# A change to a kernel

A Trainium2 kernel in raw Bass. Each change is traced through the code before it is run; then its result is given, and at the end why.

## The inputs

From the reference program:

~~~python
kernel_name = 'mk_seq_postln_d4_jaxref_r8_6b11e8'
~~~

The reference program's inputs, by name, type and shape:

~~~text
L0_attn_x: float32 [4, 512, 128]
L0_attn_time_decay: float32 [128, 1]
L0_attn_time_first: float32 [128, 1]
L0_attn_time_mix: float32 [1, 1, 128]
L0_attn_Wk: float32 [128, 128]
L0_attn_Wv: float32 [128, 128]
L0_attn_Wr: float32 [128, 128]
L0_attn_Wo: float32 [128, 128]
L0_ffn_W: float32 [8, 128, 128]
L0_ffn_b: float32 [8, 128]
L0_ffn_logits: float32 [8]
L0_ffn_u: float32 [8]
L1_attn_Wq: float32 [8, 8]
L1_attn_Wk: float32 [8, 8]
L1_attn_Wv: float32 [8, 8]
L1_attn_W_out: float32 [128, 128]
L1_attn_b_out: float32 [128]
L1_ffn_gate_w: float32 [8, 128]
L1_ffn_gate_b: float32 [8]
L1_ffn_w1: float32 [8, 128, 176]
L1_ffn_b1: float32 [8, 176]
L1_ffn_w3: float32 [8, 128, 176]
L1_ffn_b3: float32 [8, 176]
L1_ffn_w2: float32 [8, 176, 128]
L1_ffn_b2: float32 [8, 128]
L1_ffn_sw1: float32 [128, 176]
L1_ffn_sb1: float32 [176]
L1_ffn_sw3: float32 [128, 176]
L1_ffn_sb3: float32 [176]
L1_ffn_sw2: float32 [176, 128]
L1_ffn_sb2: float32 [128]
L2_attn_wq: float32 [128, 128]
L2_attn_wk: float32 [128, 128]
L2_attn_wv: float32 [128, 128]
L2_attn_wo: float32 [128, 128]
L2_ffn_ln1_w: float32 [128]
L2_ffn_ln2_w: float32 [128]
L2_ffn_wqkv: float32 [192, 128]
L2_ffn_wo: float32 [128, 128]
L2_ffn_gate_w: float32 [8, 128]
L2_ffn_w13: float32 [8, 512, 128]
L2_ffn_w2: float32 [8, 128, 256]
L3_attn_Wq: float32 [128, 128]
L3_attn_bq: float32 [128]
L3_attn_Wk: float32 [128, 32]
L3_attn_bk: float32 [32]
L3_attn_Wv: float32 [128, 32]
L3_attn_bv: float32 [32]
L3_attn_Wo: float32 [128, 128]
L3_attn_bo: float32 [128]
L3_attn_slopes: float32 [16]
L3_ffn_ln1_g: float32 [128]
L3_ffn_ln1_b: float32 [128]
L3_ffn_w1: float32 [512, 128]
L3_ffn_b1: float32 [512]
L3_ffn_ln2_g: float32 [512]
L3_ffn_ln2_b: float32 [512]
L3_ffn_w2: float32 [128, 512]
L3_ffn_b2: float32 [128]
~~~

## The kernel

This version passes the check below. Parts that the changes do not touch are left out, as marked.

~~~python
from contextlib import ExitStack
import numpy as np
import concourse.bass as bass
from concourse import mybir
F32 = mybir.dt.float32
BF16 = mybir.dt.bfloat16
ALU = mybir.AluOpType
ACT = mybir.ActivationFunctionType
AX_X = mybir.AxisListType.X
AX_XY = mybir.AxisListType.XY
P = 128
NB = 4
T = 512
NT = T // P
H = 16
HD = P // H
GH = 4
NG = H // GH
PARTS = 3
STACK = HD * PARTS * PARTS
ALIBI = 2 * PARTS
ROWS_SHIFT = P - PARTS
VW = 32
E = 8
NGATE = 9
MASKED = -1.0e30
LN_EPS = 1e-5
(L0_MIX, L0_LINEAR, L1_ATTN, L1_MOE, L2_ATTN, L2_GQA, L2_MOE, L3_ATTN, L3_FFN) = range(9)
LAST = L3_FFN
NORMS = {L0_MIX: ("ln",), L0_LINEAR: ("ln",), L1_ATTN: ("ln",), L1_MOE: ("ln",), L2_ATTN: ("ln", "rms"),
         L2_GQA: ("rms",), L2_MOE: ("ln",), L3_ATTN: ("ln", "ln"), L3_FFN: ("ln",)}
NORM_BASE = [sum(NB * len(NORMS[q]) for q in range(p)) for p in range(9)]
LAYERS = [
    dict(phase=L1_ATTN, kv=H, scale=P ** -0.5, causal=False, rope=None, alibi=False),
    dict(phase=L2_ATTN, kv=H, scale=HD ** -0.5, causal=True, rope=0, alibi=False),
    dict(phase=L2_GQA, kv=NG, scale=HD ** -0.5, causal=True, rope=1, alibi=False),
    dict(phase=L3_ATTN, kv=NG, scale=1.0, causal=True, rope=None, alibi=True),
]
PREP_USES = [5 if c["rope"] is not None else 3 for c in LAYERS]
PREP_BASE = [sum(NB * n for n in PREP_USES[:i]) for i in range(4)]
UNITS = NB * NG
MOE_CHUNKS = {L1_MOE: 13, L2_MOE: 16}
MOE_BASE = {L1_MOE: 0, L2_MOE: NB * 13}
W_COLS, _at = {}, 0
# ... lines 45 to 50 left out
W_TOTAL = _at
C_COLS, _at = {}, 0
for _n, _w in [("decay", 1), ("first", 1), ("mix", 1), ("ln1_w", 1), ("ln2_w", 1), ("bq", 1), ("bk", 1),
               ("f_ln1_g", 1), ("f_ln1_b", 1), ("f_ln2_g", 4), ("f_ln2_b", 4), ("m_b1", 13), ("m_b3", 13)]:
    C_COLS[_n] = (_at, _at + _w)
    _at += _w
C_TOTAL = _at
R_COLS, _at = {}, 0
for _n, _w in [("logits", E), ("u", E), ("l0_b", E * P), ("gate_b", E), ("b_out", P), ("bv", 32), ("bo", P),
               ("f_b1", T), ("f_b2", P)]:
    R_COLS[_n] = (_at, _at + _w)
    _at += _w
R_TOTAL = _at
def post_index(p, b):
    return b * 2 + p if p <= L0_LINEAR else b + NB * p
def norm_index(p, b):
    return b * 2 + p if p <= L0_LINEAR else b * len(NORMS[p]) + NORM_BASE[p]
def for_blocks(eng, body):
    body(0)
    with eng.Fori(1, NB) as b:
        body(b)
def at_least(eng, sem, count):
    if isinstance(count, int) and count <= 0:
        return
    eng.wait_ge(sem, count)
def build(nc, d):
    ctx = ExitStack()
    with ctx:
        def sb(name, shape, dt=F32):
            return ctx.enter_context(nc.sbuf_tensor(name, shape, dt))
        def sem(name):
            return ctx.enter_context(nc.semaphore(name))
        bank = [ctx.enter_context(nc.psum_tensor(f"bank{i}", [P, T], F32)) for i in range(8)]
        X = sb("X", [P, NB * T])
        X1buf = sb("X1", [P, NB * (T + 1)])
        X1 = X1buf[:, 0:NB * T]
        XTP = X1buf[:, :].rearrange("p (b t) -> p b t", b=NB)
        XT = sb("XT", [P, NB * T])
        XTS = sb("XTS", [P, T])
        WC = sb("WC", [P, W_TOTAL])
        CC = sb("CC", [P, C_TOTAL])
        RC = sb("RC", [P, R_TOTAL])
# ... lines 93 to 96 left out
        WSEL = sb("WSEL", [P, P])
        BSEL = sb("BSEL", [P, P])
# ... lines 99 to 101 left out
        MW2 = sb("MW2", [P, 16, P])
        MB2 = sb("MB2", [NGATE, P])
        SEL = sb("SEL", [P, 16, P], BF16)
        RWT = sb("RWT", [P, NB * T], BF16)
        RW9 = sb("RW9", [NGATE, NB * T])
        RWB = sb("RWB", [NGATE, T])
        FW1 = sb("FW1", [P, T])
        FW2 = sb("FW2", [P, 4, P])
        QS = sb("QS", [P, H, T], BF16)
        KS = sb("KS", [P, H, T], BF16)
        PQ = sb("PQ", [P, PARTS, T], BF16)
        PK = sb("PK", [P, PARTS, T], BF16)
        QF = sb("QF", [P, T])
        KF = sb("KF", [P, T])
        RA = sb("RA", [P, 2, T])
        SA = sb("RB", [P, 2, T + 1])
        RB = SA[:, :, 0:T]
        W0 = RA[:, :, :].rearrange("p a (n d) -> p (a n) d", d=P)
        VST = sb("VST", [P, NT, P])
        VA = sb("VA", [P, NT, H, VW])
        PT = [sb(f"PT{i}", [P, GH, T]) for i in range(2)]
        M = [sb(f"M{i}", [P, NT * GH]) for i in range(2)]
        MR = sb("MR", [P, NT * GH])
        MS = [sb(f"MS{i}", [P, NT, PARTS, GH], BF16) for i in range(2)]
        MSB = [sb(f"MSB{i}", [PARTS * GH, T], BF16) for i in range(2)]
        OT = sb("OT", [P, T])
        OR = sb("OR", [P, NT * GH])
        AO = sb("AO", [P, NT, P])
        AOT = sb("AOT", [P, T])
# ... lines 131 to 134 left out
        YB = sb("YB", [P, NT, P])
        N1 = sb("N1", [P, NT, P])
        N2 = sb("N2", [P, NT, P])
        ST = sb("ST", [P, NT, 6])
        MV = sb("MV", [P, NT, 2])
        MS2 = sb("MS2", [P, NT])
        VE = sb("VE", [P, NT])
        RSTD = sb("RSTD", [P, NT])
# ... lines 143 to 145 left out
        GL = sb("GL", [P, NB * NT, E])
        GE = sb("GE", [P, NB * NT, E])
        GB = sb("GB", [P, NB * NT, E])
        GR = sb("GR", [P, NB * NT, E])
        GO = sb("GO", [P, NB * NT, E])
        GM = sb("GM", [P, NB * NT])
        GW = sb("GW", [P, NB * NT, NGATE])
        GWR = sb("GWR", [P, NB * NT, NGATE])
        GWP = sb("GWP", [P, NB * NT, PARTS, NGATE], BF16)
        rev = sb("rev", [P, E])
        sel0 = sb("sel0", [P, 12, E])
        A1 = [PT[0][:, 0, :], PT[0][:, 1, :]]
        U1 = [PT[0][:, 2, :], PT[0][:, 3, :]]
        S1 = [PT[1][:, 0, :], PT[1][:, 1, :]]
        H1 = [PT[1][:, 2, :], PT[1][:, 3, :]]
        XM0, XM, KM, KE = (PT[0][:, i, :] for i in range(4))
        SG, KV, RWKV = (PT[1][:, i, :] for i in range(3))
        cols0 = sb("cols0", [P, 4])
        HG = PT[0]
        HT2 = PT[1]
        FST = sb("FST", [P, NT, 6])
        qa = sb("qa", [P, 2, 8])
        ones = sb("ones", [P, P])
        qt0 = YB[:, :, :].rearrange("p a b -> p (a b)")
        ld_x, ld_0, ld_w, ld_1, ld_m1, ld_m2, ld_f = (sem("load_" + n) for n in
                                                      ("x", "l0", "weights", "l1", "moe1", "moe2", "ffn"))
        pool_const = sem("pool_const")
# ... lines 173 to 192 left out
        scr_q = nc.dram_tensor("scr_q", [H * STACK * T], BF16, kind="Internal").ap().tensor
        scr_k = nc.dram_tensor("scr_k", [H * STACK * T], BF16, kind="Internal").ap().tensor
        def wc(name):
            return WC[:, W_COLS[name][0]:W_COLS[name][1]]
        def cc(name, i=0, rows=P):
            return CC[0:rows, C_COLS[name][0] + i:C_COLS[name][0] + i + 1]
        def rc(name):
            return RC[:, R_COLS[name][0]:R_COLS[name][1]]
        def blk(t, b):
            return t[:, b * T:(b + 1) * T] if isinstance(b, int) else t[:, bass.ds(b * T, T)]
        def tiles(ap, n=NT):
            return ap.rearrange("p (a b) -> p a b", a=n)
        Y = bank[6]
        block = ctx.enter_context(nc.Block())
        NEXT_BIAS = {L0_MIX: lambda: BSEL[:, :], L0_LINEAR: lambda: rc("b_out"), L2_MOE: lambda: rc("bo"),
                     L3_ATTN: lambda: rc("f_b2")}
        def attn_weights(L):
            return [(WQKV1[:, 0, :], None, WQKV1[:, 1, :], None, WQKV1[:, 2, :], wc("l1_out")),
                    (wc("l2_q"), wc("l2_qs"), wc("l2_k"), wc("l2_ks"), wc("l2_v"), wc("l2_o")),
                    (wc("g_q"), wc("g_qs"), wc("g_k"), wc("g_ks"), wc("g_v"), wc("g_o")),
                    (wc("l3_q"), None, wc("l3_k"), None, wc("l3_v"), wc("l3_o"))][L]
        def prep_uses(L):
            return ["q", "qs", "k", "ks", "v"] if LAYERS[L]["rope"] is not None else ["q", "k", "v"]
        def prep_places(L):
            if LAYERS[L]["rope"] is not None:
                return {(0, 0): 0, (0, 2): 1, (1, 0): 2, (1, 2): 3, (2, 0): 4}
            return {(0, 0): 0, (0, 2): 1, (2, 0): 2}
        def U(L, b, g):
            return (b + NB * L) * NG + g
        def half(L, b, g):
            return (b + NB * L) * 2 + g // 2
        def sequence(L, unit, Fori):
            unit(0, 0, ahead=(0, 2))
            with Fori(0, NB - 1) as b:
                unit(b, 1, ahead=(b, 3), prep=b + 1)
                unit(b, 2, ahead=(b + 1, 0))
                unit(b, 3, ahead=(b + 1, 1))
                unit(b + 1, 0, ahead=(b + 1, 2), end=b)
            unit(NB - 1, 1, ahead=(NB - 1, 3))
            unit(NB - 1, 2)
            unit(NB - 1, 3)
        def q_from(L, t):
            return t * P if LAYERS[L]["causal"] else 0
        def k_to(L, t):
            return (t + 1) * P if LAYERS[L]["causal"] else T
        def kv_slot(L, g, j):
            return g if LAYERS[L]["kv"] == NG else g * GH + j
        @block.sync
        def _(sp):
# ... lines 242 to 259 left out
            sp.dma_start(MW3[:, 0:13 * P], d["m1_w3"]).then_inc(ld_m1, 16)
            sp.dma_start(MW2[:, 0:13, :], d["m1_w2"]).then_inc(ld_m1, 16)
            sp.dma_start(MB2[:, :], d["m1_b2"]).then_inc(ld_m1, 16)
            sp.dma_start(FW1[:, :], d["f_w1"]).then_inc(ld_f, 16)
            sp.dma_start(FW2[:, :, :], d["f_w2"]).then_inc(ld_f, 16)
            sp.dma_start(slope[:, :], d["slopes"]).then_inc(ld_f, 16)
            def store_parts(L, b):
                B = b + NB * L
# ... lines 268 to 279 left out
            def load_stack(L, b, g):
                u = U(L, b, g)
                at_least(sp, st_ready, (u - 3) * 16)
                sp.dma_start(QS[0:STACK, g * GH:(g + 1) * GH, :],
                             bass.AP(tensor=scr_q, offset=g * GH * STACK * T, ap=[[T, STACK], [STACK * T, GH], [1, T]])
                             ).then_inc(stack_landed[g], 16)
                n = GH if LAYERS[L]["kv"] == H else 1
                sp.dma_start(KS[0:STACK, g * n:(g + 1) * n, :],
                             bass.AP(tensor=scr_k, offset=g * n * STACK * T, ap=[[T, STACK], [STACK * T, n], [1, T]])
                             ).then_inc(stack_landed[g], 16)
            def load_shift(L, b, g):
                at_least(sp, m_evac, U(L, b, g) + 1)
                for i in range(PARTS):
                    sp.dma_start(QS[ROWS_SHIFT + i:ROWS_SHIFT + i + 1, g * GH:(g + 1) * GH, :],
                                 MSB[g % 2][i * GH:(i + 1) * GH, :]).then_inc(shift_landed[g % 2], 16)
# ... lines 295 to 307 left out
                def unit(b, g, ahead=None, prep=None, end=None):
                    if g == 2 and ahead is not None:
                        load_stack(L, b + 1, 1)
                    if g == 3 and ahead is not None:
                        load_stack(L, b + 1, 2)
                    if end is not None:
                        load_stack(L, b, 3)
                    if not (g == 3 and ahead is None):
                        load_shift(L, b + (g + 1) // NG, (g + 1) % NG)
                    if prep is not None:
                        store_parts(L, prep)
                        load_stack(L, prep, 0)
                sequence(L, unit, sp.Fori)
            attention_sp(0)
            attention_sp(1)
            sp.wait_ge(xt_evac, 4 * (L1_MOE + 1))
            sp.dma_start(SEL[:, :, :], d["sel"][1]).then_inc(ld_m2, 16)
            sp.dma_start(MW1[:, :], d["m2_w1"]).then_inc(ld_m2, 16)
            sp.dma_start(MW3[:, :], d["m2_w3"]).then_inc(ld_m2, 16)
            sp.dma_start(MW2[:, :, :], d["m2_w2"]).then_inc(ld_m2, 16)
            attention_sp(2)
            attention_sp(3)
# ... lines 330 to 334 left out
        def _(pool):
            g = nc.gpsimd
            def wait(sem, count):
                at_least(pool, sem, count)
                if not isinstance(count, int):
                    pool.sem_inc(pool_passed, 1)
# ... lines 341 to 356 left out
            def rstd(idx, eps):
                wait(var_ready, idx + 1)
                g.tensor_scalar(VE[:, :], MS2[:, :], eps, 1.0, ALU.add, ALU.mult)
                pool.drain()
                g.tensor_tensor(RSTD[:, :], VE[:, :], neg_half[:, :], ALU.pow).then_inc(rstd_ready, 1)
            def post(p, b):
# ... lines 363 to 373 left out
                if p in NEXT_BIAS:
# ... lines 375 to 377 left out
                    g.tensor_tensor(tiles(blk(X, b)), N1[:, :, :], bias.rearrange("p (a b) -> p a b", a=1).to_broadcast([P, NT, P]),
                                    ALU.add).then_inc(x_saved, 1)
                else:
                    g.tensor_copy(blk(X, b), N1[:, :, :].rearrange("p a b -> p (a b)")).then_inc(x_saved, 1)
# ... lines 382 to 385 left out
            def layer0_pool(b):
                wait(kvr_ready, b)
                xs = XTP[:, b, 0:T] if isinstance(b, int) else XTP[:, bass.ds(b, 1), 0:T].rearrange("p a b -> p (a b)")
                g.tensor_tensor(XM0, xs, cols0[:, 0:1].to_broadcast([P, T]), ALU.mult).then_inc(xm0_ready, 1)
                post(L0_MIX, b)
                post(L0_LINEAR, b)
            for_blocks(pool, layer0_pool)
            def split(src, tmp, parts, n):
                g.tensor_copy(parts[0:n, 0, :], src)
                pool.drain()
                g.tensor_tensor(tmp, src, parts[0:n, 0, :], ALU.subtract)
                pool.drain()
                g.tensor_copy(parts[0:n, 1, :], tmp)
                pool.drain()
                g.tensor_tensor(parts[0:n, 2, :], tmp, parts[0:n, 1, :], ALU.subtract).then_inc(parts_ready, 1)
            def prep_pool(L, b):
                B = b + NB * L
# ... lines 403 to 420 left out
            def place_v(L, b, gg):
                c = LAYERS[L]
                n = GH if c["kv"] == H else 1
                wait(prep_evac, (b + 1) * PREP_USES[L] + PREP_BASE[L])
                wait(pv_done, (U(L, b, gg) - 3) * NT)
                g.tensor_copy(VA[:, :, gg * n:(gg + 1) * n, 0:HD],
                              VST[:, :, gg * n * HD:(gg + 1) * n * HD].rearrange("p t (h e) -> p t h e", e=HD)
                              ).then_inc(v_placed, 1)
# ... lines 429 to 433 left out
                def unit(b, gg, ahead=None, prep=None, end=None):
                    if prep is not None:
                        prep_pool(L, prep)
                    if gg == 2 and ahead is not None:
                        place_v(L, b + 1, 0)
                        place_v(L, b + 1, 1)
                    if gg == 3 and ahead is not None:
                        place_v(L, b + 1, 2)
                    if end is not None:
                        place_v(L, b, 3)
                        post(p, end)
                sequence(L, unit, pool.Fori)
                post(p, NB - 1)
            def moe_pool(p):
                if p == L1_MOE:
                    def body(b):
                        wait(gt_evac, b * 2 + 2)
                        wait(y_ready, b + NB * p)
                        g.tensor_copy(RWB[:, :], blk(RW9, b)).then_inc(rwb_ready, 1)
                        post(p, b)
                    for_blocks(pool, body)
                else:
                    with pool.Fori(0, NB) as b:
                        post(p, b)
# ... lines 458 to 463 left out
            def ffn_pool(b):
                wait(xt_evac, b + NB * LAST - NB + 1)
                wait(fu_ready, b * NT)
                g.tensor_copy(XTS[:, :], blk(XT, b)).then_inc(xts_ready, 1)
                wait(fv_ready, b + 1)
                g.tensor_scalar(VE[:, :], MS2[:, :], LN_EPS, 1.0, ALU.add, ALU.mult)
                pool.drain()
                g.tensor_tensor(RSTD[:, :], VE[:, :], neg_half[:, :], ALU.pow).then_inc(fr_ready, 1)
                post(LAST, b)
            for_blocks(pool, ffn_pool)
        @block.scalar
        def _(act):
            a = nc.scalar
            def xt_out(p, b):
                act.wait_ge(xt_ready, post_index(p, b) + 1)
                dst = XTS[:, :] if p == L0_MIX else blk(XT, b)
                src = (bank[6] if p in (L1_ATTN, L2_ATTN, L2_GQA, L3_ATTN) else bank[7])[:, :]
                if p == L2_ATTN:
                    i = a.activation(dst, src, ACT.Copy, scale=cc("ln1_w"))
                elif p == L2_GQA:
                    i = a.activation(dst, src, ACT.Copy, scale=cc("ln2_w"))
                elif p == L3_ATTN:
                    i = a.activation(dst, src, ACT.Identity, scale=cc("f_ln1_g"), bias=cc("f_ln1_b"))
                else:
                    i = a.activation(dst, src, ACT.Copy)
                i.then_inc(xt_evac, 1)
# ... lines 490 to 499 left out
            a.activation(cols0[:, 2:3], cols0[:, 1:2], ACT.Exp, scale=-1.0)
            a.activation(cols0[:, 3:4], cc("first"), ACT.Exp).then_inc(c0a, 1)
            def layer0_act(b):
                act.wait_ge(km_ready, b + 1)
                a.activation(KE, KM, ACT.Exp).then_inc(ke_ready, 1)
                a.activation(SG, bank[2][:, :], ACT.Sigmoid).then_inc(sg_ready, 1)
                xt_out(L0_MIX, b)
                xt_out(L0_LINEAR, b)
            for_blocks(act, layer0_act)
            def prep_act(L, b, i):
                c = LAYERS[L]
                B = b + NB * L
# ... lines 512 to 531 left out
            def m_out(L, b, g):
                w = U(L, b, g)
                act.wait_ge(mt_ready, w + 1)
                at_least(act, shift_landed[g % 2], half(L, b, g) * 48)
                a.activation(MSB[g % 2][:, :], bank[7][0:PARTS * GH, 0:T // 2].bitcast(BF16), ACT.Copy).then_inc(m_evac, 1)
            def o_out(L, u, g):
                act.wait_ge(pv_done, (u + 1) * NT)
                a.activation(OT[:, :], bank[4 + g % 2][:, :], ACT.Copy).then_inc(o_evac, 1)
            def ao_out(L, b):
                B = b + NB * L
                act.wait_ge(ao_ready, B + 1)
                at_least(act, y_ready, b + NB * LAYERS[L]["phase"])
                a.activation(AOT[:, :], bank[6][:, :], ACT.Copy).then_inc(ao_evac, 1)
            def attention_act(L):
                c = LAYERS[L]
                p = c["phase"]
                for i in range(PREP_USES[L]):
                    prep_act(L, 0, i)
                m_out(L, 0, 0)
                places = prep_places(L)
                def unit(b, g, ahead=None, prep=None, end=None):
                    u = U(L, b, g)
                    for kt in range(NT):
                        q0 = q_from(L, kt)
                        at_least(act, pv_done, u * NT + kt - 1)
                        for j in range(GH):
                            n = u * 16 + kt * GH + j
                            act.wait_ge(st_ready, n + 1)
                            a.activation(PT[kt % 2][:, j, q0:T], bank[2 + j % 2][:, 0:T - q0], ACT.Exp,
                                         scale=c["scale"]).then_inc(exp_done, 1)
                            if prep is not None and j % 2 and (kt, j - 1) in places:
                                prep_act(L, prep, places[(kt, j - 1)])
                            if kt == 0 and j == 3 and not (isinstance(b, int) and b == 0 and g == 0):
                                o_out(L, u - 1, g - 1)
                            if kt == 1 and j == 0 and not (g == 3 and ahead is None):
                                m_out(L, b + (g + 1) // NG, (g + 1) % NG)
                            if end is not None and kt == 2 and j == 1:
                                ao_out(L, end)
                            if end is not None and kt == 3 and j == 3:
                                xt_out(p, end)
                sequence(L, unit, act.Fori)
                o_out(L, U(L, NB - 1, NG - 1), NG - 1)
                ao_out(L, NB - 1)
                xt_out(p, NB - 1)
            def moe_act(p):
                act.wait_ge(gm_ready, 1 if p == L1_MOE else 2)
                a.activation(GE[:, :, :], GL[:, :, :], ACT.Exp).then_inc(ge_ready, 1)
                gi = 0 if p == L1_MOE else 1
                for b in range(NB):
                    act.wait_ge(gt_ready, (gi * NB + b) * 2 + 1)
                    a.activation(blk(RW9, b), bank[6][0:NGATE, :], ACT.Copy).then_inc(gt_evac, 1)
                    act.wait_ge(gt_ready, (gi * NB + b) * 2 + 2)
                    a.activation(blk(RWT, b)[0:PARTS * NGATE, :], bank[7][0:PARTS * NGATE, 0:T // 2].bitcast(BF16), ACT.Copy).then_inc(gt_evac, 1)
                n = MOE_CHUNKS[p]
                def body(b):
                    k0 = b * n + MOE_BASE[p]
                    for c in range(n + 1):
                        if c < n:
                            act.wait_ge(ab_ready, k0 + c + 1)
                            if p == L1_MOE:
                                at_least(act, u_ready, k0 + c - 1)
                                a.activation(A1[c % 2], bank[c % 2][:, :], ACT.Identity, bias=cc("m_b1", c)).then_inc(a_evac, 1)
                            else:
                                at_least(act, u_ready, k0 + c - 1)
                                a.activation(A1[c % 2], bank[c % 2][:, :], ACT.Silu).then_inc(a_evac, 1)
                        if c and p == L1_MOE:
                            act.wait_ge(u_ready, k0 + c)
                            at_least(act, h_ready, k0 + c - 2)
                            a.activation(S1[(c - 1) % 2], U1[(c - 1) % 2], ACT.Silu).then_inc(s1_ready, 1)
                    xt_out(p, b)
                for_blocks(act, body)
            attention_act(0)
            moe_act(L1_MOE)
            attention_act(1)
            attention_act(2)
            moe_act(L2_MOE)
            attention_act(3)
            def ffn_act(b):
                for i in range(NT):
                    act.wait_ge(fb_ready, b * NT + i + 1)
                    a.activation(HG[:, i, :], HG[:, i, :], ACT.Gelu).then_inc(fg_ready, 1)
                for c in range(4):
                    act.wait_ge(ft_ready, b * 4 + c + 1)
                    if c == 0:
                        at_least(act, y_ready, b + NB * LAST)
                    a.activation(HT2[:, c, :], bank[2 + c % 2][:, :], ACT.Identity, scale=cc("f_ln2_g", c), bias=cc("f_ln2_b", c)).then_inc(ft_evac, 1)
            for_blocks(act, ffn_act)
        @block.vector
        def _(dve):
            v = nc.vector
            def stats(src):
                for i in range(NT):
                    v.bn_stats(ST[:, i, :], src[:, i, :])
                dve.drain()
                for i in range(NT):
                    v.bn_aggr(MV[:, i, :], ST[:, i, :])
                dve.drain()
            def norm(kind, src, dst, idx, first):
                stats(src)
                if kind == "ln":
                    v.tensor_copy(MS2[:, :], MV[:, :, 1]).then_inc(var_ready, 1)
                else:
                    v.tensor_tensor(MS2[:, :], MV[:, :, 0], MV[:, :, 0], ALU.mult)
                    dve.drain()
                    v.tensor_tensor(MS2[:, :], MS2[:, :], MV[:, :, 1], ALU.add).then_inc(var_ready, 1)
            def scale(kind, src, dst, idx):
                dve.wait_ge(rstd_ready, idx + 1)
                for i in range(NT):
                    if kind == "ln":
                        r = v.tensor_scalar(dst[:, i, :], src[:, i, :], MV[:, i, 0:1], RSTD[:, i:i + 1], ALU.subtract, ALU.mult)
                    else:
                        r = v.tensor_scalar(dst[:, i, :], src[:, i, :], RSTD[:, i:i + 1], None, ALU.mult)
                return r
            def post_sum(p, b):
                pi = post_index(p, b)
                dve.wait_ge(y_ready, pi + 1)
                before = NB * LAST if p == LAST else pi
                at_least(dve, x_saved, before)
                at_least(dve, xt_ready, before)
                if p == LAST:
                    at_least(dve, out_done, b * 16)
                if p == L2_MOE:
                    v.tensor_tensor(YB[:, :, :], tiles(Y[:, :]), tiles(blk(X1, b)), ALU.add).then_inc(y_added, 1)
                    dve.drain()
                    v.tensor_tensor(YB[:, :, :], YB[:, :, :], tiles(blk(X, b)), ALU.add)
                else:
                    v.tensor_tensor(YB[:, :, :], tiles(Y[:, :]), tiles(blk(X, b)), ALU.add).then_inc(y_added, 1)
                dve.drain()
                norm(NORMS[p][0], YB, N1, 0, True)
            def post_norm(p, b):
                n0 = norm_index(p, b)
                if len(NORMS[p]) == 1:
                    scale(NORMS[p][0], YB, N2 if p == L2_GQA else N1, n0).then_inc(normed, 1)
                    return
                scale(NORMS[p][0], YB, N1, n0)
                dve.drain()
                norm(NORMS[p][1], N1, N2, 1, False)
                scale(NORMS[p][1], N1, N2, n0 + 1).then_inc(normed, 1)
# ... lines 670 to 687 left out
            for i in range(E):
# ... lines 689 to 695 left out
                dve.drain()
            v.tensor_scalar(cols0[:, 0:1], cc("mix"), -1.0, 1.0, ALU.mult, ALU.add).then_inc(c0b, 1)
            v.tensor_scalar(zcol[:, :], cc("mix"), 0.0, None, ALU.mult).then_inc(sel_ready, 1)
            dve.drain().then_inc(o_normed, 1)
            dve.wait_ge(c0a, 1)
            dve.wait_ge(ld_x, 48)
            def layer0_dve(b):
                xb = XTP[:, b, 1:T + 1] if isinstance(b, int) else XTP[:, bass.ds(b, 1), 1:T + 1].rearrange("p a b -> p (a b)")
                dve.wait_ge(xm0_ready, b + 1)
                v.scalar_tensor_tensor(XM, xb, cc("mix"), XM0, ALU.mult, ALU.add).then_inc(xm_ready, 1)
                dve.wait_ge(kvr_ready, b + 1)
                v.tensor_scalar(KM, bank[0][:, :], 60.0, None, ALU.min).then_inc(km_ready, 1)
# ... lines 708 to 729 left out
            def prep_dve(L, b, i):
                c = LAYERS[L]
                B = b + NB * L
# ... lines 733 to 735 left out
                if what == "v":
                    if c["alibi"]:
                        dve.wait_ge(proj_ready, base + i + 1)
                        at_least(dve, v_placed, B * NG)
                        v.tensor_tensor(VST[:, :, 0:nk], tiles(bank[6][:, :])[:, :, 0:nk],
                                        rc("bv").rearrange("p (a b) -> p a b", a=1).to_broadcast([P, NT, nk]), ALU.add).then_inc(prep_evac, 1)
                elif c["rope"] is not None:
                    n, k = (P, 0) if what[0] == "q" else (nk, 1)
# ... lines 744 to 748 left out
            def reduce(L, b, g, i):
                w = U(L, b, g)
                kl = k_to(L, i // GH)
                dve.wait_ge(s_ready, w * 16 + i + 1)
                v.tensor_reduce(M[g % 2][:, i:i + 1], bank[i % 2][:, 0:kl], AX_X, ALU.max, negate=True).then_inc(max_done, 1)
            def shift(L, b, g):
                w = U(L, b, g)
# ... lines 756 to 767 left out
            def o_norm(L, b, g, u):
                dve.wait_ge(ot_ready, u + 1)
                o = bank[7][:, :].rearrange("p (t j e) -> p t j e", t=NT, j=GH)
                r = OR[:, :].rearrange("p (t j e) -> p t j e", t=NT, j=GH)
                v.reciprocal(r, o[:, :, :, HD:HD + 1])
                dve.drain()
                v.tensor_tensor(AO[:, :, g * 32:(g + 1) * 32].rearrange("p t (j e) -> p t j e", j=GH), o[:, :, :, 0:HD],
                                r.to_broadcast([P, NT, GH, HD]), ALU.mult).then_inc(o_normed, 1)
# ... lines 776 to 807 left out
            def top(src, onehot, tmp, keep):
                bc = lambda t: t.rearrange("p (a b) -> p a b", b=1).to_broadcast([P, NB * NT, E])
                v.tensor_reduce(GM[:, :], src, AX_X, ALU.max)
                dve.drain()
                v.tensor_tensor(tmp, src, bc(GM[:, :]), ALU.is_ge)
                dve.drain()
                v.tensor_tensor(tmp, tmp, rev[:, :].rearrange("p (a b) -> p a b", a=1).to_broadcast([P, NB * NT, E]), ALU.mult)
                dve.drain()
                v.tensor_reduce(GM[:, :], tmp, AX_X, ALU.max)
                dve.drain()
                v.tensor_tensor(onehot, tmp, bc(GM[:, :]), ALU.is_equal)
                dve.drain()
            def gates(p):
                gi = 0 if p == L1_MOE else 1
                bc = lambda t: t.rearrange("p (a b) -> p a b", b=1).to_broadcast([P, NB * NT, E])
                dve.wait_ge(lg_ready, gi + 1)
                lg = bank[5][:, 0:NB * NT * E].rearrange("p (a b) -> p a b", b=E)
                v.tensor_reduce(GM[:, :], lg, AX_X, ALU.max)
                dve.drain()
                v.tensor_tensor(GL[:, :, :], lg, bc(GM[:, :]), ALU.subtract).then_inc(gm_ready, 1)
                dve.wait_ge(ge_ready, gi + 1)
                v.tensor_reduce(GM[:, :], GE[:, :, :], AX_X, ALU.add)
                dve.drain()
                v.reciprocal(GM[:, :], GM[:, :])
                dve.drain()
                v.tensor_tensor(GE[:, :, :], GE[:, :, :], bc(GM[:, :]), ALU.mult)
                dve.drain()
                if p == L1_MOE:
                    v.tensor_tensor(GB[:, :, :], GE[:, :, :], rc("gate_b").rearrange("p (a b) -> p a b", a=1).to_broadcast([P, NB * NT, E]), ALU.add)
                else:
                    v.tensor_copy(GB[:, :, :], GE[:, :, :])
                dve.drain()
                top(GB[:, :, :], GO[:, :, :], GR[:, :, :], True)
                v.scalar_tensor_tensor(GB[:, :, :], GO[:, :, :], MASKED, GB[:, :, :], ALU.mult, ALU.add)
                dve.drain()
                top(GB[:, :, :], GL[:, :, :], GR[:, :, :], False)
                v.tensor_tensor(GO[:, :, :], GO[:, :, :], GL[:, :, :], ALU.add)
                dve.drain()
                w = GW[:, :, 0:E]
                v.memset(GW[:, :, E:NGATE], 1.0 if p == L1_MOE else 0.0)
                v.tensor_tensor(w, GE[:, :, :], GO[:, :, :], ALU.mult)
                dve.drain()
                if p == L2_MOE:
                    v.tensor_reduce(GM[:, :], w, AX_X, ALU.add)
                    dve.drain()
                    v.reciprocal(GM[:, :], GM[:, :])
                    dve.drain()
                    v.tensor_tensor(w, w, bc(GM[:, :]), ALU.mult)
                    dve.drain()
                v.tensor_copy(GWP[:, :, 0, :], GW[:, :, :])
                dve.drain()
                v.tensor_tensor(GWR[:, :, :], GW[:, :, :], GWP[:, :, 0, :], ALU.subtract)
                dve.drain()
                v.tensor_copy(GWP[:, :, 1, :], GWR[:, :, :])
                dve.drain()
                v.tensor_tensor(GWP[:, :, 2, :], GWR[:, :, :], GWP[:, :, 1, :], ALU.subtract).then_inc(gw_ready, 1)
            def moe_dve(p):
                gates(p)
                n = MOE_CHUNKS[p]
                def body(b):
                    k0 = b * n + MOE_BASE[p]
                    for c in range(n + 1):
                        if c < n:
                            dve.wait_ge(a_evac, k0 + c + 1)
                            if p == L1_MOE:
                                at_least(dve, s1_ready, b * n + c - 1)
                                v.scalar_tensor_tensor(U1[c % 2], bank[2 + c % 2][:, :], cc("m_b3", c), A1[c % 2], ALU.add, ALU.mult).then_inc(u_ready, 1)
                            else:
                                v.tensor_tensor(U1[c % 2], bank[2 + c % 2][:, :], A1[c % 2], ALU.mult).then_inc(u_ready, 1)
                        if c:
                            if p == L1_MOE:
                                dve.wait_ge(s1_ready, b * n + c)
                            else:
                                dve.drain()
                            at_least(dve, yc_done, k0 + c - 2)
                            v.tensor_tensor(H1[(c - 1) % 2], bank[4 + (c - 1) % 2][:, :], (S1 if p == L1_MOE else U1)[(c - 1) % 2],
                                            ALU.mult).then_inc(h_ready, 1)
                    post_sum(p, b)
                    post_norm(p, b)
                for_blocks(dve, body)
            def ternary():
                dve.wait_ge(ld_f, 48)
                w2 = FW2[:, :, :].rearrange("p a b -> p (a b)")
                v.tensor_reduce(qa[:, 0, 0:1], FW1[:, :], AX_X, ALU.add, apply_absolute_value=True)
                v.tensor_reduce(qa[:, 0, 1:2], w2, AX_X, ALU.add, apply_absolute_value=True).then_inc(qs_ready, 1)
                dve.wait_ge(qm_ready, 1)
                v.tensor_scalar(qa[:, 0, 2:4], bank[5][:, 0:2], 1.0 / (T * P), 1e-5, ALU.mult, ALU.max)
                dve.drain()
                v.reciprocal(qa[:, 0, 4:6], qa[:, 0, 2:4])
                dve.drain()
                v.reciprocal(qa[:, 0, 6:8], qa[:, 0, 4:6])
                dve.drain()
                for i, w in enumerate((FW1[:, :], w2)):
                    v.tensor_scalar(qt0[:, :], w, qa[:, 0, 4 + i:5 + i], 12582912.0, ALU.mult, ALU.add)
                    dve.drain()
                    v.tensor_scalar(qt0[:, :], qt0[:, :], 12582912.0, 1.0, ALU.subtract, ALU.min)
                    dve.drain()
                    v.tensor_scalar(qt0[:, :], qt0[:, :], -1.0, qa[:, 0, 6 + i:7 + i], ALU.max, ALU.mult)
                    dve.drain()
                    v.tensor_tensor(qt0[:, :], qt0[:, :], w, ALU.subtract)
                    dve.drain()
                    v.tensor_tensor(w, w, qt0[:, :], ALU.add)
                    dve.drain()
                v.tensor_scalar(bqs[:, :], cc("bq"), HD ** -0.5, None, ALU.mult)
                v.tensor_copy(slope_p[:, 0:1], slope[:, :])
                dve.drain()
                v.tensor_tensor(slope_r[:, :], slope[:, :], slope_p[:, 0:1], ALU.subtract)
                dve.drain()
                v.tensor_copy(slope_p[:, 1:2], slope_r[:, :])
                dve.drain()
                v.tensor_tensor(slope_p[:, 2:3], slope_r[:, :], slope_p[:, 1:2], ALU.subtract)
                dve.drain()
                v.tensor_copy(slope_w[:, :, :], slope_p[:, :].rearrange("p (a b) -> p a b", b=1).to_broadcast([H, PARTS, T])).then_inc(slope_ready, 1)
# ... lines 921 to 927 left out
            def ffn_dve(b):
                for i in range(NT):
                    dve.wait_ge(fu_ready, b * NT + i + 1)
                    if i == 0:
                        at_least(dve, ft_ready, b * 4)
                    v.tensor_tensor(HG[:, i, :], bank[i % 2][:, :], rc("f_b1"), ALU.add).then_inc(fb_ready, 1)
                for i in range(NT):
                    dve.wait_ge(fg_ready, b * NT + i + 1)
# ... lines 936 to 949 left out
        def _(pe):
            mm = nc.tensor.matmul
            tr = nc.tensor.transpose
            def xt(p, b, to):
                src = N2 if p in (L2_ATTN, L2_GQA, L3_ATTN) else N1
                pe.wait_ge(normed, post_index(p, b) + 1)
                at_least(pe, xt_evac, post_index(p, b))
                for i in range(NT):
                    r = tr(to[:, i * P:(i + 1) * P], src[:, i, :], ident[:, :])
                r.then_inc(xt_ready, 1)
            def y_out(lhs, w, b, p):
                for i in range(NT):
                    r = mm(Y[:, i * P:(i + 1) * P], lhs[:, i * P:(i + 1) * P], w, start=True, stop=True)
                r.then_inc(y_ready, 1)
# ... lines 964 to 979 left out
            def prep_pe(L, b, i):
                c = LAYERS[L]
                B = b + NB * L
# ... lines 983 to 1028 left out
            def values(L, b, g, kt):
                u = U(L, b, g)
                q0 = q_from(L, kt)
                if kt == 0:
                    pe.wait_ge(v_placed, u + 1)
                pe.wait_ge(exp_done, u * 16 + kt * GH + GH)
                for j in range(GH):
                    r = mm(bank[4 + g % 2][32 * j:32 * (j + 1), q0:T], VA[:, kt, kv_slot(L, g, j), :], PT[kt % 2][:, j, q0:T],
                           start=(kt == 0), stop=(kt == NT - 1))
                r.then_inc(pv_done, 1)
            def shift_t(L, b, g):
                w = U(L, b, g)
                pe.wait_ge(m_split, w + 1)
                pe.wait_ge(o_normed, w - 1) if not isinstance(w, int) or w > 1 else None
                to = bank[7][0:PARTS * GH, 0:T // 2].bitcast(BF16)
                for t in range(NT):
                    r = tr(to[:, t * P:(t + 1) * P], MS[g % 2][:, t, :, :].rearrange("p a b -> p (a b)"), identb[:, :])
                r.then_inc(mt_ready, 1)
            def o_t(L, u, shifts, last=False):
                pe.wait_ge(o_evac, u + 1)
                pe.wait_ge(m_evac, shifts)
                if last:
                    pe.wait_ge(o_normed, u + 1)
                for t in range(NT):
                    r = tr(bank[7][:, t * P:(t + 1) * P], OT[:, t * P:(t + 1) * P], ident[:, :])
                r.then_inc(ot_ready, 1)
            def ao_t(L, b, preps):
                pe.wait_ge(o_normed, U(L, b, NG - 1) + 2)
                at_least(pe, prep_evac, preps)
                for t in range(NT):
                    r = tr(bank[6][:, t * P:(t + 1) * P], AO[:, t, :], ident[:, :])
                r.then_inc(ao_ready, 1)
            def attention_pe(L):
# ... lines 1062 to 1106 left out
                y_out(AOT, wo, NB - 1, p)
                xt(p, NB - 1, bank[6])
            def moe_pe(p):
                gi = 0 if p == L1_MOE else 1
                n = MOE_CHUNKS[p]
                pe.wait_ge(xt_evac, NB * p)
                pe.wait_ge(ld_m1 if p == L1_MOE else ld_m2, 80 if p == L1_MOE else 64)
                pe.wait_ge(pool_const, 5)
                for i in range(NB * NT):
                    r = mm(bank[5][:, i * E:(i + 1) * E], XT[:, i * P:(i + 1) * P], wc("l1_gate" if p == L1_MOE else "l2_gate"),
                           start=True, stop=True)
                r.then_inc(lg_ready, 1)
                pe.wait_ge(gw_ready, gi + 1)
                for b in range(NB):
                    at_least(pe, gt_evac, (gi * NB + b) * 2)
                    for i in range(NT):
                        r = tr(bank[6][0:NGATE, i * P:(i + 1) * P], GW[:, b * NT + i, :], ident[:, :])
                    r.then_inc(gt_ready, 1)
                    to = bank[7][0:PARTS * NGATE, 0:T // 2].bitcast(BF16)
                    for i in range(NT):
                        r = tr(to[:, i * P:(i + 1) * P], GWP[:, b * NT + i, :, :].rearrange("p a b -> p (a b)"), identb[:, :])
                    r.then_inc(gt_ready, 1)
                pe.wait_ge(gt_evac, (gi * NB + NB) * 2)
                def up(b, c):
                    k0 = b * n + MOE_BASE[p]
                    at_least(pe, u_ready, k0 + c - 1)
                    at_least(pe, h_ready, k0 + c - 1)
                    mm(bank[c % 2][:, :], MW1[:, c * P:(c + 1) * P], blk(XT, b), start=True, stop=True)
                    mm(bank[2 + c % 2][:, :], MW3[:, c * P:(c + 1) * P], blk(XT, b), start=True, stop=True)
                    mm(bank[4 + c % 2][:, :], SEL[:, c, :], blk(RWT, b), start=True, stop=True).then_inc(ab_ready, 1)
                def down(b, c):
                    k0 = b * n + MOE_BASE[p]
                    if c == 0:
                        at_least(pe, y_added, b + NB * p)
                    pe.wait_ge(h_ready, k0 + c + 1)
                    for i in range(NT):
                        r = mm(Y[:, i * P:(i + 1) * P], H1[c % 2][:, i * P:(i + 1) * P], MW2[:, c, :], start=(c == 0 and i == 0),
                               stop=(p == L2_MOE and c == n - 1), skip_group_check=True)
                    r.then_inc(yc_done, 1)
                def body(b):
                    for c in range(n + 1):
                        if c < n:
                            up(b, c)
                        if c:
                            down(b, c - 1)
                    if p == L1_MOE:
                        pe.wait_ge(rwb_ready, b + 1)
                        for i in range(NT):
                            r = mm(Y[:, i * P:(i + 1) * P], RWB[:, i * P:(i + 1) * P], MB2[:, :], start=False, stop=True, skip_group_check=True)
                    else:
                        r = None
                    if r is not None:
                        r.then_inc(y_ready, 1)
                    else:
                        pe.drain().then_inc(y_ready, 1)
                    xt(p, b, bank[7])
                for_blocks(pe, body)
                if p == L1_MOE:
                    pe.wait_ge(qs_ready, 1)
                    mm(bank[5][:, 0:2], ones[:, :], qa[:, 0, 0:2], start=True, stop=True).then_inc(qm_ready, 1)
            attention_pe(0)
            moe_pe(L1_MOE)
            attention_pe(1)
            attention_pe(2)
            moe_pe(L2_MOE)
            attention_pe(3)
            def ffn_pe(b):
                pe.wait_ge(xts_ready, b + NB * 4 + 1)
                for i in range(NT):
                    at_least(pe, fb_ready, b * NT + i - 1)
                    if i == 0:
                        pe.wait_ge(xt_evac, NB * LAST)
                    mm(bank[i % 2][:, :], XTS[:, i * P:(i + 1) * P], FW1[:, :], start=True, stop=True).then_inc(fu_ready, 1)
                pe.wait_ge(fn_ready, b + 1)
                for c in range(4):
# ... lines 1182 to 1193 left out
def _rotary(interleaved):
    freqs = np.float32(1.0) / np.float32(10000.0) ** (np.arange(0, HD, 2, dtype=np.float32) / np.float32(HD))
    angle = np.arange(T, dtype=np.float32)[None, :] * freqs[:, None].astype(np.float32)
    ch = np.arange(P) % HD
    f = ch // 2 if interleaved else ch % (HD // 2)
    sign = np.where((ch % 2 == 0) if interleaved else (ch < HD // 2), -1.0, 1.0).astype(np.float32)
    return np.stack([np.cos(angle)[f], np.sin(angle)[f] * sign[:, None]]).astype(np.float32)
def _swap(n, interleaved):
    ch = np.arange(n)
    return ch ^ 1 if interleaved else ch ^ (HD // 2)
def kernel(**inputs):
# ... lines 1205 to 1224 left out
    def col(v):
        out = np.zeros((-(-v.size // P) * P,), np.float32)
        out[:v.size] = v.reshape(-1)
        return out.reshape(-1, P).T
# ... lines 1229 to 1246 left out
    n1 = 13 * P
    def up(we, ws):
        out = np.zeros((P, n1), np.float32)
        out[:, :E * f1] = we.transpose(1, 0, 2).reshape(P, E * f1)
        out[:, E * f1:(E + 1) * f1] = ws
        return out
# ... lines 1253 to 1274 left out
    arrays["kpos"] = c(np.broadcast_to(np.tile(kp, (PARTS, 1))[:, None, :], (ALIBI, NG, T)))
    nc = bacc.Bacc("TRN2", target_bir_lowering=False, num_devices=1)
    d = {n: nc.dram_tensor("in_" + n, v.shape, mybir.dt.from_np(v.dtype), kind="ExternalInput").ap() for n, v in arrays.items()}
    d["out"] = nc.dram_tensor("out_x", (NB, T, P), F32, kind="ExternalOutput").ap()
# ... lines 1279 to 1282 left out
~~~

## The check

Each version is built for the chip and then run in the instruction-level simulator with its race detector on. The run must end, and the outputs must be finite and agree with the reference within bounds. A version can fail by a data race, a semaphore race, a deadlock, NaN or inf, wrong values, a read of memory that it has not written, or a refusal by the build. The simulator fills memory that was never written with NaN and refuses most reads of bytes that still belong to an earlier tile.

## Change 1, to the kernel above

~~~diff
--- before.py
+++ after.py
@@ -29,6 +29,8 @@
 LAST = L3_FFN
 NORMS = {L0_MIX: ("ln",), L0_LINEAR: ("ln",), L1_ATTN: ("ln",), L1_MOE: ("ln",), L2_ATTN: ("ln", "rms"),
          L2_GQA: ("rms",), L2_MOE: ("ln",), L3_ATTN: ("ln", "ln"), L3_FFN: ("ln",)}
+NH1 = 4
+SUM_AT, NORM_AT, XT_AT, XT_OUT_AT = 2, 4, 6, 6
 NORM_BASE = [sum(NB * len(NORMS[q]) for q in range(p)) for p in range(9)]
 LAYERS = [
     dict(phase=L1_ATTN, kv=H, scale=P ** -0.5, causal=False, rope=None, alibi=False),
@@ -156,8 +158,8 @@
         sel0 = sb("sel0", [P, 12, E])
         A1 = [PT[0][:, 0, :], PT[0][:, 1, :]]
         U1 = [PT[0][:, 2, :], PT[0][:, 3, :]]
-        S1 = [PT[1][:, 0, :], PT[1][:, 1, :]]
-        H1 = [PT[1][:, 2, :], PT[1][:, 3, :]]
+        S1 = [QF[:, :], KF[:, :]]
+        H1 = [PT[1][:, i, :] for i in range(NH1)]
         XM0, XM, KM, KE = (PT[0][:, i, :] for i in range(4))
         SG, KV, RWKV = (PT[1][:, i, :] for i in range(3))
         cols0 = sb("cols0", [P, 4])
@@ -588,18 +590,19 @@
                     for c in range(n + 1):
                         if c < n:
                             act.wait_ge(ab_ready, k0 + c + 1)
+                            at_least(act, u_ready, k0 + c - 1)
                             if p == L1_MOE:
-                                at_least(act, u_ready, k0 + c - 1)
                                 a.activation(A1[c % 2], bank[c % 2][:, :], ACT.Identity, bias=cc("m_b1", c)).then_inc(a_evac, 1)
                             else:
-                                at_least(act, u_ready, k0 + c - 1)
                                 a.activation(A1[c % 2], bank[c % 2][:, :], ACT.Silu).then_inc(a_evac, 1)
                         if c and p == L1_MOE:
                             act.wait_ge(u_ready, k0 + c)
                             at_least(act, h_ready, k0 + c - 2)
                             a.activation(S1[(c - 1) % 2], U1[(c - 1) % 2], ACT.Silu).then_inc(s1_ready, 1)
-                    xt_out(p, b)
+                        if c == XT_OUT_AT and not (isinstance(b, int) and b == 0):
+                            xt_out(p, b - 1)
                 for_blocks(act, body)
+                xt_out(p, NB - 1)
             attention_act(0)
             moe_act(L1_MOE)
             attention_act(1)
@@ -864,8 +867,14 @@
             def moe_dve(p):
                 gates(p)
                 n = MOE_CHUNKS[p]
+                def gated(b, c):
+                    k = b * n + MOE_BASE[p] + c
+                    at_least(dve, yc_done, k + 1 - NH1)
+                    v.tensor_tensor(H1[c % NH1], bank[4 + c % 2][:, :], (S1 if p == L1_MOE else U1)[c % 2],
+                                    ALU.mult).then_inc(h_ready, 1)
                 def body(b):
                     k0 = b * n + MOE_BASE[p]
+                    first = isinstance(b, int) and b == 0
                     for c in range(n + 1):
                         if c < n:
                             dve.wait_ge(a_evac, k0 + c + 1)
@@ -874,17 +883,18 @@
                                 v.scalar_tensor_tensor(U1[c % 2], bank[2 + c % 2][:, :], cc("m_b3", c), A1[c % 2], ALU.add, ALU.mult).then_inc(u_ready, 1)
                             else:
                                 v.tensor_tensor(U1[c % 2], bank[2 + c % 2][:, :], A1[c % 2], ALU.mult).then_inc(u_ready, 1)
-                        if c:
-                            if p == L1_MOE:
-                                dve.wait_ge(s1_ready, b * n + c)
-                            else:
                                 dve.drain()
-                            at_least(dve, yc_done, k0 + c - 2)
-                            v.tensor_tensor(H1[(c - 1) % 2], bank[4 + (c - 1) % 2][:, :], (S1 if p == L1_MOE else U1)[(c - 1) % 2],
-                                            ALU.mult).then_inc(h_ready, 1)
-                    post_sum(p, b)
-                    post_norm(p, b)
+                                gated(b, c)
+                        if c and p == L1_MOE:
+                            dve.wait_ge(s1_ready, b * n + c)
+                            gated(b, c - 1)
+                        if c == SUM_AT and not first:
+                            post_sum(p, b - 1)
+                        if c == NORM_AT and not first:
+                            post_norm(p, b - 1)
                 for_blocks(dve, body)
+                post_sum(p, NB - 1)
+                post_norm(p, NB - 1)
             def ternary():
                 dve.wait_ge(ld_f, 48)
                 w2 = FW2[:, :, :].rearrange("p a b -> p (a b)")
@@ -1135,32 +1145,39 @@
                     mm(bank[2 + c % 2][:, :], MW3[:, c * P:(c + 1) * P], blk(XT, b), start=True, stop=True)
                     mm(bank[4 + c % 2][:, :], SEL[:, c, :], blk(RWT, b), start=True, stop=True).then_inc(ab_ready, 1)
                 def down(b, c):
-                    k0 = b * n + MOE_BASE[p]
+                    k = b * n + MOE_BASE[p] + c
                     if c == 0:
                         at_least(pe, y_added, b + NB * p)
-                    pe.wait_ge(h_ready, k0 + c + 1)
+                    pe.wait_ge(h_ready, k + 1)
                     for i in range(NT):
-                        r = mm(Y[:, i * P:(i + 1) * P], H1[c % 2][:, i * P:(i + 1) * P], MW2[:, c, :], start=(c == 0 and i == 0),
+                        r = mm(Y[:, i * P:(i + 1) * P], H1[c % NH1][:, i * P:(i + 1) * P], MW2[:, c, :], start=(c == 0 and i == 0),
                                stop=(p == L2_MOE and c == n - 1), skip_group_check=True)
                     r.then_inc(yc_done, 1)
-                def body(b):
-                    for c in range(n + 1):
-                        if c < n:
-                            up(b, c)
-                        if c:
-                            down(b, c - 1)
-                    if p == L1_MOE:
+                    if c == n - 1 and p == L1_MOE:
                         pe.wait_ge(rwb_ready, b + 1)
                         for i in range(NT):
                             r = mm(Y[:, i * P:(i + 1) * P], RWB[:, i * P:(i + 1) * P], MB2[:, :], start=False, stop=True, skip_group_check=True)
-                    else:
-                        r = None
-                    if r is not None:
                         r.then_inc(y_ready, 1)
-                    else:
+                    elif c == n - 1:
                         pe.drain().then_inc(y_ready, 1)
-                    xt(p, b, bank[7])
+                def body(b):
+                    first = isinstance(b, int) and b == 0
+                    for c in range(n):
+                        up(b, c)
+                        if c < SUM_AT:
+                            if not first:
+                                down(b - 1, n - 2 + c)
+                        elif c == SUM_AT + 1:
+                            down(b, 0)
+                            down(b, 1)
+                        elif c > SUM_AT + 1:
+                            down(b, c - 2)
+                        if c == XT_AT and not first:
+                            xt(p, b - 1, bank[7])
                 for_blocks(pe, body)
+                down(NB - 1, n - 2)
+                down(NB - 1, n - 1)
+                xt(p, NB - 1, bank[7])
                 if p == L1_MOE:
                     pe.wait_ge(qs_ready, 1)
                     mm(bank[5][:, 0:2], ones[:, :], qa[:, 0, 0:2], start=True, stop=True).then_inc(qm_ready, 1)
~~~

### Trace

1. The hunks in order.
 - Constants: NH1=4, SUM_AT=2, NORM_AT=4, XT_AT=XT_OUT_AT=6.
 - Buffers: S1 moves from PT[1] slices 0 and 1 to QF and KF. H1 grows from two slices to all four of PT[1].
 - Scalar: the `u_ready` wait is hoisted out of both branches; `xt_out` of block b-1 moves to c == 6 of block b, with one after the loop.
 - Vector: new `gated`, slot `c % NH1`, wait `yc_done` at `k + 1 - NH1`. In L2 it follows U1 at once after a drain. `post_sum` and `post_norm` of b-1 move to c == 2 and c == 4.
 - Tensor: `down` reads `H1[c % NH1]` and holds the end of the block. `body` lags `down` by two chunks, the last two going into the next block; `xt` moves to c == 6.

2. S1 shapes: QF and KF are [P, T] F32, the same as the old slices. In L1_MOE, S1 is written by Scalar and read by Vector in `gated`. Attention 1 follows only after `moe_pe` has passed `down(NB - 1, n - 1)`, whose `wait_ge(h_ready, k + 1)` requires every S1 read to be complete. On the entry side, `moe_pe` waits `xt_evac` at NB * p, so attention 0 is finished before the first `ab_ready`. The prep readers of QF are partly left out, but their parts feed that finished attention.

3. S1 slot reuse in L1: Scalar at c writes `S1[(c - 1) % 2]` after `h_ready` reaches k0+c-2, meaning chunk c-3 was consumed. At a block boundary 13 is odd: block 1, c=1 writes S1[0], and chunk 12 of block 0 also used S1[0]. The wait is h_ready >= 13+1-2 = 12, which covers chunks 0 to 11 only. Does anything else cover chunk 12's read? Scalar at c=1 first waits `ab_ready` >= 15, incremented by `up(1, 1)`, which waits `h_ready` >= 13+1-1 = 13. Chunk 12's multiply is therefore done, and that line closes it.

4. U1 and A1 have the same odd boundary. U1[0] in block 1, c=0: Vector waits `s1_ready` >= 12 in the text, yet chunk 12's U1[0] is read by Scalar for S1 as s1 number 13. Vector at c=12+1 of block 0 already waited `s1_ready` >= 13, so that read is over. A1[0] in block 1, c=0: Scalar waits `u_ready` >= 12, but before that, at c=13 of block 0, it waited `u_ready` >= 13. Both are ordered.

5. PSUM banks 0, 2 and 4 at the boundary: `up(1, 0)` waits u_ready >= 12 and h_ready >= 12, while chunk 12 of block 0 used the same banks 0, 2 and 4. Has something ordered the reads of chunk 12 first? In the new `body`, c=12 of block 0 issues up(0,12), then down(0,10), which waits h_ready >= 11. Then block 1 issues up(1,0) with u_ready >= 12 and h_ready >= 12. Chunk 12's reads of bank 0 (Scalar, a_evac 13), bank 2 (Vector, u_ready 13) and bank 4 (Vector, h_ready 13) are covered by none of these. In the old body down(0,12) waited h_ready >= 13 before block 1 began; that wait is now issued only at c=1. So up(1,0) may write bank 0, 2 and 4 while chunk 12 is still being read or is not read yet.

6. Timing of that: u_ready reaches 12 with chunk 11. h_ready 12 arrives in Vector's c=12 trip, after `U1` for chunk 12 was issued:
 - At c=12 Vector waits a_evac >= 13, writes U1[0] (u_ready 13), waits s1_ready >= 12, then runs gated(0,11) (h_ready 12).
 - So h_ready 12 implies a_evac 13 and the U1 of chunk 12. Banks 0 and 2 are closed by queue order on Vector, which is strict FIFO.
 - Bank 4 remains: gated(0,12) runs at c=13 after `wait_ge(s1_ready, 13)`, later than h_ready 12.
 
 Once h_ready is 12, Tensor issues up(1,0), whose third matmul `mm(bank[4 + c % 2][:, :], SEL[:, c, :], ...)` overwrites bank 4. Vector meanwhile has yet to read bank 4 for chunk 12, after Scalar's Silu. Nothing orders the two. The PSUM section of the Trainium skill states that a Tensor write and a Vector read on one bank and quadrant collide with no arbitration.

7. H1 at the same boundary: gated(1,0) writes H1[0], and chunk 12 of block 0 also lives in H1[12 % 4] = H1[0]. The wait is yc_done >= 13+1-4 = 10, which covers chunks 0 to 9. down(0,12) is issued on Tensor after up(1,1). Vector reaches gated(1,0) at c=1 after a_evac >= 15, fed by ab_ready from up(1,1), which precedes down(0,12) in the queue. So the write of H1[0] and the read by down(0,12) are unordered too.

8. L2: n=16 is a multiple of 2 and of 4, so slots continue across blocks. gated(b,0) waits yc_done >= k-3, exactly the previous slot user. Banks: up(b,0) waits h_ready k0-1, covering chunk 14, the last user of bank 4. This phase closes.

9. Does it hang before these faults? In block 1, down(0,11) at c=0 needs h_ready 12, present. down(0,12) at c=1 needs h_ready 13, given by Vector at block 0's c=13, whose s1_ready 13 needs only Scalar. y_ready then follows after rwb_ready >= 1, which Pool gives from y_ready >= NB * p. Vector's post_sum at c=2 needs this y_ready, and Tensor reaches c=2 with up(1,2) before waiting on y_added at c=3. post_norm at c=4 needs Pool only; xt at c=6 follows `normed`, and xt_out at Scalar c=6 follows xt. No cycle appears.

10. Deferred tail: `post_sum(p, NB - 1)` after the loop matches Tensor's last downs, and `xt_out(p, NB - 1)` matches the last xt. The counts agree with post_index.

11. Weighing: the first fault met is in L1_MOE between blocks 0 and 1, where up(1,0) writes bank 4 unordered with gated(0,12)'s read. On the likely schedule the SEL matmul lands before chunk 12's read, which could also give wrong values. H1[0] follows with a second missing order. With the race detector on, the forecast is a report of a data race before any output comparison.

Verdict before the run: it fails with a data race (chance of passing: 3 in 100).

### Result

The version failed with a data race.

~~~text
PsumBankConflict: PSUM bank conflict (core 0): DVE READ(bank4) and the earlier PE WRITE(bank4) both use PSUM bank 4, partitions 0-31, and nothing orders them: the earlier instruction is PE instruction #1178 and engine DVE is only synchronized with PE instructions through #1171.
Prior Instruction I-9129 :  PE Matmult out=[dt.float32@bank4_set:[[512, 128], [1, 512]]] in=[dt.bfloat16@RWT_set:R[PE_tmp_9127][[2048, 128], [1, 512]], dt.bfloat16@SEL_set:[[2048, 128], [1, 128]]] start_tensor_calc=True stop_tensor_calc=True tile_size=(128, 128) tile_position=(0, 0)  update:S[pe_ab]++1
Current Instruction I-5164 : DVE TensorTensor wait:S[pe_chunk]>=9 out=[dt.float32@PT1_set:[[2048, 128], [1, 512]]] in=[dt.float32@bank4_set:[[512, 128], [1, 512]], dt.float32@QF_set:[[512, 128], [1, 512]]] op=AluOpType.mult  update:S[dve_h]++1
~~~

## Trying a fix

Steps 5 and 6 found this fault: the DVE instruction's `S[pe_chunk]>=9` is `gated(0, 12)`, since 12+1-4=9, reading bank 4 and `QF`; PE #1178 is the `SEL` matmul of `up(1, 0)`. Step 7's missing order on `H1[0]` is the same odd-count slip and is mended too.

~~~diff
--- before.py
+++ after.py
@@ -870,5 +870,5 @@
                 def gated(b, c):
                     k = b * n + MOE_BASE[p] + c
-                    at_least(dve, yc_done, k + 1 - NH1)
+                    at_least(dve, yc_done, k if c == 0 and n % NH1 else k + 1 - NH1)
                     v.tensor_tensor(H1[c % NH1], bank[4 + c % 2][:, :], (S1 if p == L1_MOE else U1)[c % 2],
                                     ALU.mult).then_inc(h_ready, 1)
@@ -1141,5 +1141,5 @@
                     k0 = b * n + MOE_BASE[p]
                     at_least(pe, u_ready, k0 + c - 1)
-                    at_least(pe, h_ready, k0 + c - 1)
+                    at_least(pe, h_ready, k0 if c == 0 and n % 2 else k0 + c - 1)
                     mm(bank[c % 2][:, :], MW1[:, c * P:(c + 1) * P], blk(XT, b), start=True, stop=True)
                     mm(bank[2 + c % 2][:, :], MW3[:, c * P:(c + 1) * P], blk(XT, b), start=True, stop=True)
~~~

`up(1, 0)` now waits for `h_ready` 13, after the last reads of banks 0, 2 and 4. `gated(1, 0)` waits for `yc_done` 13, after `down(0, 12)` has read `H1[0]`. Neither wait closes a cycle: `gated(0, 12)` needs only `yc_done` 9, and `down(0, 12)` needs `h_ready` 13. The deferred norms and their left-out Pool lines could still hide a second fault, but the printed counts agree, so passing is likely. Chance of passing: 84 in 100.

The patched version passed the check.

The patched version passed; it was not run on a chip. It cures the fault. Two counts were raised together, so the `H1[0]` one is not proven alone. The higher `h_ready` count also holds the matmuls of `up(1, 0)` into banks 0 and 2, which `h_ready` 12 already closed; that is more than the fault needs. The try's "needs only `yc_done` 9" is false: `gated(0, 12)` also waits for `s1_ready` 13, which Scalar raises. Nor is the `H1[0]` slip one of an odd count: `H1` has four slots, and 13 is not a multiple of four.

## Why change 1 failed

The rule is from the code: a slot's or bank's next writer must be ordered after its last reader, by a wait for that reader's count or by a chain of other waits, explicit drains and queue order. With 13 chunks the usual distance does not count that reader at c = 0. In the starting kernel `down(0, 12)` stood before `up(1, 0)` in the Tensor queue, and its own `h_ready` wait protected the bank.

The race is real on a chip too: the matmul can replace the data before it is read, and the Trainium skill's PSUM page says an overlapping Tensor write and Vector read on one bank and quadrant raises an error and gives mostly wrong data.

The trace in hindsight. The forecast was right, and step 6 decided it. Step 5 overreached with "covered by none of these" and "may write bank 0, 2 and 4": only bank 4 is open, since `h_ready` 12 follows `a_evac` 13 and chunk 12's U1, as step 6 itself corrected.

Step 7's second fault is sound in the code, but no run showed it: the failing run stopped at bank 4, and the patched version orders `gated(1, 0)` after `down(0, 12)`. Step 2 leaned partly on left-out prep lines. The failing run did not settle step 9; the patched version ran to its end, with two waits at higher counts than in the code that step 9 traced. Step 9's "needs only Scalar" is too short: Scalar's Silu for `s1_ready` 13 waits for `u_ready` 13 and `h_ready` 11. Vector raises both before it waits for `s1_ready` 13, so no cycle follows.

To carry over. When a software pipeline moves a consumer past a loop's block boundary, check whether the chunk count is a multiple of each slot or bank rotation, and recount every `c - 1` style wait on the first trips of a block against the last real user, unless another wait or queue order already covers that user. Look too for waits inside the moved block that had protected later instructions.
